# A change to a kernel

A Trainium2 kernel in raw Bass. Each change is traced through the code before it is run; then its result is given, and at the end why.

## The inputs

The reference program's inputs, by name, type and shape:

~~~text
L0_attn_x: float32 [8, 1024, 512]
L0_attn_W1: float32 [512, 3072]
L0_attn_b1: float32 [3072]
L0_attn_W2: float32 [1024, 512]
L0_attn_b2: float32 [512]
L0_attn_init_h: float32 [1024]
L0_ffn_gate_w: float32 [512, 32]
L0_ffn_shared_gate_w: float32 [512, 1024]
L0_ffn_shared_up_w: float32 [512, 1024]
L0_ffn_shared_down_w: float32 [1024, 512]
L0_ffn_routed_gate_w: float32 [32, 512, 1024]
L0_ffn_routed_up_w: float32 [32, 512, 1024]
L0_ffn_routed_down_w: float32 [32, 1024, 512]
~~~

## The kernel

This version passes the check below. Parts that the changes do not touch are left out, as marked.

~~~python
from contextlib import ExitStack
import concourse.bass as bass
from concourse import mybir
ALU = mybir.AluOpType
ACT = mybir.ActivationFunctionType
F32 = mybir.dt.float32
F32R = mybir.dt.float32r
BF16 = mybir.dt.bfloat16
I32 = mybir.dt.int32
U32 = mybir.dt.uint32
AX_X = mybir.AxisListType.X
P = 128
CHUNK = 512
TILES = CHUNK // P
EPS = 1e-5
UNIT = 32
PIECE = 384
SIZES = (8, 10, 12)
class Shapes:
    def __init__(self, x, W1, gate_w, sgw):
        self.B, self.S, self.D = x.shape
        self.T = self.B * self.S
        self.KD = self.D // P
# ... lines 24 to 26 left out
        self.I = sgw.shape[1]
        self.NI = self.I // P
        self.NCH = self.T // CHUNK
        self.NT = self.T // P
        self.NU = self.T // UNIT + self.E * SIZES[0]
        self.MOST = (self.T - 1) // PIECE
        self.ROWS = self.NU * UNIT // P + 1
# ... lines 34 to 45 left out
    def sem(self, name):
        self.sems.append(self.nc.alloc_semaphore(name))
        return self.sems[-1]
def settle(eng, settled):
    eng.sem_inc(settled, 1)
# ... lines 51 to 54 left out
def round_hi(act, hi, raw, done):
    act.activation(hi, raw, ACT.Copy).then_inc(done, 1)
def leave_lo(eng, lo, raw, hi, done):
    eng.tensor_tensor(lo, raw, hi, ALU.subtract).then_inc(done, 1)
def at_least(eng, sem, value):
    if not isinstance(value, int) or value > 0:
        eng.wait_ge(sem, value)
FIRST_PIECE, FIRST_UNIT, FIRST_THIRD, FULL, LAST = range(5)
def shared_sweep(nc, z, x, gate_w, sgw, suw, sdw, xT, xT_dram, xs_dram, ss_dram, onehot, ident, tok_dram,
                 slot, token, plan, b1, b1s, init_h, i0):
    NT, T = z.NT, z.T
    N = NT * z.E
    KD, NI, E, D, I, NCH = z.KD, z.NI, z.E, z.D, z.I, z.NCH
# ... lines 68 to 70 left out
    with ExitStack() as ctx:
        k = Kit(nc, ctx)
        gup = [k.sb(f"gu_{h}", [P, 2, KD, I], F32R) for h in ("hi", "lo")]
        dnp = [k.sb(f"dn_{h}", [P, NI, D], F32R) for h in ("hi", "lo")]
        rt = k.sb("router", [P, KD, 2, E], F32R)
        QC = I // TILES
        y = k.sb("y_sb", [P, 2, D])
        assert 2 * D == KD * QC
# ... lines 79 to 86 left out
        def down_part(n):
            ks = slice(n * NI // TILES, (n + 1) * NI // TILES)
            part(("down", n), [w[:, ks, :] for w in dnp], sdw.rearrange("(k p) d -> p k d", p=P)[:, ks, :])
        part("router", [rt[:, :, n, :] for n in range(2)], gate_w.rearrange("(k p) e -> p k e", p=P))
        for n in range(TILES):
            cols = slice(n * QC, (n + 1) * QC)
# ... lines 93 to 97 left out
        x_in = k.sb("x_in", [P, 2, TILES, D])
        xn = k.sb("xn", [P, TILES, D])
# ... lines 100 to 105 left out
        half = k.sb("half", [P, TILES])
# ... lines 107 to 116 left out
        assert len(pieces) <= 4 and N <= TILES * D
# ... lines 118 to 122 left out
        before = k.sb("before", [P, P], BF16)
# ... lines 124 to 135 left out
        hT = k.sb("hT", [P, 2, NI, CHUNK], F32R)
        psG = [k.ps(f"psG{i}", [P, CHUNK]) for i in range(2)]
        psU = [k.ps(f"psU{i}", [P, CHUNK]) for i in range(2)]
        psY = [k.ps(f"psY{i}", [P, D]) for i in range(2)]
# ... lines 140 to 142 left out
        def turned(c, q):
            if isinstance(c, int) and c == 0 and q > 0:
                return (psG[0], psG[1], psU[0])[q - 1][:].rearrange("p (k t) -> p k t", k=KD)
            return psT[:]
        def late(c):
            return not (isinstance(c, int) and c < 2)
# ... lines 149 to 154 left out
        def by_expert(c):
            if isinstance(c, int) and c == 0:
# ... lines 157 to 161 left out
        assert KD == TILES and D == KD * P and P == KD * 32
# ... lines 163 to 190 left out
        settled = k.sem("settled1")
# ... lines 192 to 207 left out
        y_mm = k.sem("y_mm")
# ... lines 209 to 224 left out
        def weights(c, b, split):
            if isinstance(c, int) and c == 0:
# ... lines 227 to 229 left out
                elif b % 2 == 1:
                    split(("down", b // 2))
        @block.sync
        def _(sp):
# ... lines 234 to 252 left out
            def one(c, j, it, more, more2):
                if more and late(c + 1):
                    quarters(c + 1, 0)
                if more2 and not (isinstance(c, int) and c == 0):
# ... lines 257 to 261 left out
                for q in range(TILES):
# ... lines 263 to 265 left out
                    sp.dma_start(ss_t[c * TILES + q][:, 0:D], y[:, q % 2]).then_inc(y_stored[q % 2], 16)
# ... lines 267 to 293 left out
        def _(pool):
# ... lines 295 to 301 left out
            def prep(c, j, it):
                pool.wait_ge(r0_done, c + 1)
                settle(pool, settled)
                pool.tensor_scalar(vr[:], mv[:, j, :, 1], EPS, None, ALU.add).then_inc(newton, 1)
# ... lines 306 to 308 left out
                pool.tensor_tensor(half[:], vrr[:], r0[:], ALU.mult).then_inc(newton, 1)
                pool.wait_ge(newton, c * 5 + 3)
                settle(pool, settled)
                pool.tensor_scalar(vr[:], half[:], -0.5, 1.5, ALU.mult, ALU.add).then_inc(newton, 1)
# ... lines 313 to 316 left out
            def scale(c, j, it):
# ... lines 318 to 323 left out
                settle(pool, settled)
                for q in range(TILES):
                    pool.tensor_scalar(x_in[:, j, q], x_in[:, j, q], mv[:, j, q, 0:1], rs[:, q:q + 1],
                                       ALU.subtract, ALU.mult).then_inc(xs_done, 1)
# ... lines 328 to 344 left out
        def _(act):
# ... lines 346 to 370 left out
            def h_hi(c, b):
                act.wait_ge(h_done, c * NI + b + 1)
                if b == 0:
                    at_least(act, y_mm, c * TILES)
                act.activation(hT[:, 0, b], h[:, b % 2], ACT.Copy).then_inc(hhi_done, 1)
            def one(c, j, it, more, more2):
                for b in range(NI):
# ... lines 378 to 383 left out
                    if more and turned_after(c, b) is not None:
                        x_hi(*nxt(c, j, it), turned_after(c, b))
                    weights(c, b, hi)
                    if b == 2 and isinstance(c, int) and c == 0:
# ... lines 388 to 391 left out
                for q in range(TILES):
                    act.wait_ge(y_mm, c * TILES + q + 1)
                    at_least(act, y_stored[q % 2], (c * (TILES // 2) + q // 2) * 16)
                    act.activation(y[:, q % 2], psY[q % 2][:], ACT.Copy).then_inc(y_copied, 1)
# ... lines 396 to 408 left out
        def _(dve):
# ... lines 410 to 414 left out
            def stats_of(c, j, it, q):
                if isinstance(c, int) and c == 0:
# ... lines 417 to 422 left out
            def moments(c, j, it):
# ... lines 424 to 426 left out
                settle(dve, settled)
                for q in range(TILES):
                    dve.bn_aggr(mv[:, j, q], stats[:, q]).then_inc(mv_done, 1)
            def normalise(c, j, it):
# ... lines 431 to 435 left out
                for q in range(TILES):
                    if late(c):
                        dve.tensor_scalar(xn[:, q].rearrange("p (a k i) -> p a k i", a=KD, k=KD),
                                          by_quarter(x_in[:, j, q]), mv[:, j, q, 0:1], rstd[:, j, q:q + 1],
                                          ALU.subtract, ALU.mult).then_inc(xn_done, 1)
                        continue
                    dve.tensor_scalar(xn[:, q], x_in[:, j, q], mv[:, j, q, 0:1], rstd[:, j, q:q + 1],
                                      ALU.subtract, ALU.mult).then_inc(xn_done, 1)
# ... lines 444 to 446 left out
            def x_lo(c, j, it, q):
                dve.wait_ge(xhi_done, c * TILES + q + 1)
                sl = slice(q * P, (q + 1) * P)
                if late(c):
                    dve.tensor_tensor(by_block(xT[j][:, 1, :, sl]), turned_quarters(q), by_block(xT[j][:, 0, :, sl]),
                                      ALU.subtract).then_inc(xlo_done, 1)
                    return
                dve.tensor_tensor(xT[j][:, 1, :, sl], turned(c, q), xT[j][:, 0, :, sl], ALU.subtract)\
# ... lines 455 to 460 left out
            def route(c, j, it):
                dve.wait_ge(by_token_done, c + 1)
                at_least(dve, topi_done, c * TILES)
                dve.tensor_reduce(logits[:], by_token.rearrange("p q (h e) -> p q e h", h=2), AX_X, ALU.add)\
# ... lines 465 to 467 left out
                settle(dve, settled)
# ... lines 469 to 472 left out
                settle(dve, settled)
# ... lines 474 to 486 left out
            def h_lo(c, b):
                dve.wait_ge(hhi_done, c * NI + b + 1)
                dve.tensor_tensor(hT[:, 1, b], h[:, b % 2], hT[:, 0, b], ALU.subtract).then_inc(hlo_done, 1)
# ... lines 490 to 494 left out
            def counts(n):
                t0, t1 = pieces[n]
                dve.wait_ge(piece_mm, n + 1)
                dve.tensor_copy(tot[:, :, t0:t1], psY[n % 2][:, 0:(t1 - t0) * E].rearrange("p (t e) -> p e t", e=E))\
                    .then_inc(piece_read, 1)
            def sort(b):
# ... lines 501 to 505 left out
                elif b == 3:
                    dve.wait_ge(piece_read, len(pieces))
                    fl = lambda a: a.rearrange("p e t -> p (e t)")
                    link(dve.tensor_tensor_scan(fl(incl), fl(tot), fl(tot), 0.0, ALU.add, ALU.max))
                elif b == 4:
                    link(dve.tensor_tensor(base, incl, tot, ALU.subtract))
                    link(dve.tensor_tensor(count[:], incl[:, :, NT - 1], base[:, :, 0], ALU.subtract))
                    link(dve.tensor_scalar(count[:], count[:], 1.0, 1.0, ALU.max, ALU.subtract))
# ... lines 514 to 519 left out
                elif b == 5:
                    link(dve.tensor_copy(plan[:, FULL], full_i[:]))
                    link(dve.scalar_tensor_tensor(count[:], plan[:, FULL], -float(PIECE), count[:], ALU.mult, ALU.add))
                    link(dve.tensor_copy(count_i[:], count[:]))
                    link(dve.tensor_single_scalar(last_i[:], count_i[:], UNIT.bit_length() - 1, ALU.arith_shift_right))
                    link(dve.tensor_copy(plan[:, LAST], last_i[:]))
                    link(dve.tensor_scalar(plan[:, LAST], plan[:, LAST], 1.0, float(SIZES[0]), ALU.add, ALU.max))
                    for size, wanted in zip(SIZES[1:], SIZES):
                        for n in range(wanted + 1, size):
                            link(dve.scalar_tensor_tensor(plan[:, LAST], plan[:, LAST], float(n), plan[:, LAST],
                                                          ALU.is_equal, ALU.add))
                    dve.tensor_scalar(amount[:, 0], plan[:, FULL], 1.0, None, ALU.add)
                    dve.scalar_tensor_tensor(amount[:, 1], plan[:, FULL], float(PIECE // UNIT), plan[:, LAST],
                                             ALU.mult, ALU.add)
                    link(dve.scalar_tensor_tensor(amount[:, 2], plan[:, LAST], float(2 * P // UNIT), plan[:, FULL],
                                                  ALU.is_gt, ALU.add))
                    for n in range(3):
                        ins = dve.tensor_tensor_scan(before_next[:, n], amount[:, n], amount[:, n], 0.0, ALU.add, ALU.max)
                    link(ins)
                    link(dve.tensor_tensor(plan[:, 0:3], before_next[:], amount[:], ALU.subtract))
                    link(dve.scalar_tensor_tensor(off[:], plan[:, FIRST_UNIT], float(UNIT), base[:, :, 0],
                                                  ALU.mult, ALU.subtract))
                elif b == 6:
                    for e in range(E):
                        ins = dve.tensor_scalar(base[:, e, :], base[:, e, :], off[:, e:e + 1], None, ALU.add)
                    link(ins)
                elif b == 7:
                    for n, (t0, t1) in enumerate(pieces):
                        dve.wait_ge(piece_mm, len(pieces) + n + 1)
                        dve.tensor_tensor(cand[:, t0:t1], psY[n % 2][:, 0:(t1 - t0) * E].rearrange("p (t e) -> p t e", e=E),
                                          base[:, :, t0:t1].rearrange("p e t -> p t e"), ALU.add).then_inc(piece_read, 1)
                    dve.wait_ge(piece_read, 2 * len(pieces))
            def slots():
                link(dve.tensor_tensor(cand, cand, onehot[:], ALU.mult))
                link(dve.tensor_reduce(slot_f[:], cand, AX_X, ALU.add))
                link(dve.tensor_copy(slot[:], slot_f[:]))
            def one(c, j, it, more, more2):
                for b in range(NI):
# ... lines 558 to 562 left out
                    if b == 2 and isinstance(c, int) and c == 0:
                        route(c, j, it)
                    if more and late(c + 1) and turned_after(c, b + 1) is not None:
                        turn(*nxt(c, j, it), turned_after(c, b + 1))
                    if more and turned_after(c, b) is not None:
                        x_lo(*nxt(c, j, it), turned_after(c, b))
                    weights(c, b, lo)
                    if isinstance(c, int) and c == 0:
# ... lines 571 to 574 left out
                    if more2 and b >= NI - TILES and not (isinstance(c, int) and c == 0):
                        stats_of(*nxt2(c, j, it), b - NI + TILES)
                h_lo(c, NI - 1)
                if more2 and isinstance(c, int) and c == 0:
# ... lines 579 to 604 left out
        def _(pe):
            pe.wait_ge(const_done, 4)
            def transposes(c, j, it, q):
                pe.wait_ge(xn_done, c * TILES + q + 1)
                if not (isinstance(c, int) and c == 0):
# ... lines 610 to 612 left out
                for kb in range(KD):
                    mm = pe.transpose(turned(c, q)[:, kb, :], xn[:, q, kb * P:(kb + 1) * P], ident[:])
                mm.then_inc(xpose_done, 1)
            def router(c, j, it):
                pe.wait_ge(xlo_done, (c + 1) * TILES)
                at_least(pe, by_expert_done, c)
                for kb in range(KD):
                    for a in range(2):
                        mm = pe.matmul(psL[:], rt[:, kb].rearrange("p h e -> p (h e)"), xT[j][:, a, kb, :],
                                       start=(kb == 0 and a == 0), stop=(kb == KD - 1 and a == 1))
                mm.then_inc(logits_mm, 1)
            def turn_logits(c, j, it):
                pe.wait_ge(by_expert_done, c + 1)
                at_least(pe, logits_done, c)
                settle(pe, settled)
                for q in range(TILES):
                    mm = pe.transpose(by_token[:, q, :], by_expert(c)[:, q * P:(q + 1) * P], ident[0:2 * E, 0:2 * E])
                mm.then_inc(by_token_done, 1)
            def sort(b):
                cols = onehot[:].rearrange("p t e -> p (t e)")
                for w, b0, n0 in ((ones, 0, 0), (before, 5, len(pieces))):
                    here = range(2 * (b - b0), min(2 * (b - b0) + 2, len(pieces))) if b0 <= b < b0 + 2 else ()
                    for n in here:
# ... lines 636 to 641 left out
                        pe.matmul(psY[n % 2][:, 0:(t1 - t0) * E], w[:], cols[:, t0 * E:t1 * E],
                                  start=True, stop=True).then_inc(piece_mm, 1)
            def one(c, j, it, more, more2):
                first = isinstance(c, int) and c == 0
                for b in range(NI):
                    cols = slice(b * P, (b + 1) * P)
                    for m, bank, done, freed in ((0, psG[b % 2], g_mm, sg_done), (1, psU[b % 2], u_mm, h_done)):
# ... lines 649 to 651 left out
                        for kb in range(KD):
                            mm = matmul_pairs(pe, bank[:], (gup[0][:, m, kb, cols], gup[1][:, m, kb, cols]),
                                              (xT[j][:, 0, kb, :], xT[j][:, 1, kb, :]), kb == 0, kb == KD - 1)
                        mm.then_inc(done, 1)
# ... lines 656 to 659 left out
                    if more and not late(c + 1) and turned_after(c, b) is not None:
# ... lines 661 to 667 left out
                for q in range(TILES):
                    sl = slice(q * P, (q + 1) * P)
                    at_least(pe, y_copied, c * TILES + q - 1)
                    for kb in range(NI):
                        if q == 0:
                            pe.wait_ge(hlo_done, c * NI + kb + 1)
                            if first and kb % 2 == 0:
                                pe.wait_ge(w_lo, order.index(("down", kb // 2)) + 1)
                        mm = matmul_pairs(pe, psY[q % 2][:], (hT[:, 0, kb, sl], hT[:, 1, kb, sl]),
                                          (dnp[0][:, kb, :], dnp[1][:, kb, :]), kb == 0, kb == NI - 1)
                    mm.then_inc(y_mm, 1)
# ... lines 679 to 684 left out
def recurrence(nc, k, z, place, banks, xT, xT_dram, W1, b1s, W2, b2, i0, ss_dram, slot, token, tok_dram, plan,
               orders, listed, orders_done, lists_done):
    KD, NB, D, B, NCH = z.KD, z.NB, z.D, z.B, z.NCH
    CPS = z.S // CHUNK
    assert CPS == 2 and B >= 2
# ... lines 690 to 695 left out
    w2 = [place(f"w2_{h}", [P, NB, D], 150 + 16 * n, F32R) for n, h in enumerate(("hi", "lo"))]
# ... lines 697 to 708 left out
    b2all = place("b2all", [P, D], 142)
    b2row = place("b2row", [1, D], 144)
    hT = place("rhT", [P, 2, CHUNK], 146, F32R)
    y = place("ry", [P, TILES, D], 182)
# ... lines 713 to 718 left out
    spare = place("raw_spare", [P, TILES, D], 190)
    assert KD * 3 * P <= 3 * D and TILES == 4
# ... lines 721 to 723 left out
    gate, psY = banks[0:4], banks[4:8]
# ... lines 725 to 737 left out
    y_mm, y_done = k.sem("rec_y_mm"), k.sem("rec_y_done")
# ... lines 739 to 743 left out
    settled = k.sem("settled2")
# ... lines 745 to 755 left out
    def sync(sp, after_first, before_last_two, before_last):
# ... lines 757 to 765 left out
        def store(c, place):
            for q in range(TILES):
                sp.wait_ge(y_done, c * TILES + q + 1)
                sp.dma_start(ss_t[place * TILES + q][:, D:2 * D], y[:, q]).then_inc(y_stored[q], 16)
        load_weights(0)
        sp.dma_start(b2row[:], b2.rearrange("(a n) -> a n", a=1)).then_inc(small, 16)
        for kb in range(1, NB):
# ... lines 773 to 790 left out
    def gpsimd(pool, after_first):
# ... lines 792 to 795 left out
        def tail(U, kb):
            pool.wait_ge(scan_done, U + 1)
            settle(pool, settled)
# ... lines 799 to 812 left out
    def scalar(act, in_last):
# ... lines 814 to 816 left out
        def split(U):
            act.wait_ge(scan_done, U + 1)
            act.wait_ge(out_mm, U)
            act.activation(hT[:, 0, :], hs[:], ACT.Copy).then_inc(hi_done, 1)
# ... lines 821 to 828 left out
        def body(u0, seq, first):
            act.preload_act_table_set(SIGMOID_SET)
            for n in range(UPS):
# ... lines 832 to 852 left out
                if isinstance(seq, int) and seq == B - 1 and n == UPS - 5:
# ... lines 854 to 859 left out
    def vector(dve, after_lists, in_last, after_last):
        dve.tensor_scalar(bh5[:], b1s[:, GH * NB:(GH + 1) * NB], 0.5, None, ALU.add).then_inc(consts, 1)
        dve.wait_ge(init_done, 1)
        dve.scalar_tensor_tensor(start[:], i0[:], 0.5, i1[:], ALU.add, ALU.max).then_inc(consts, 1)
        def scan(U, n):
# ... lines 865 to 874 left out
            dve.tensor_tensor_scan(hs[:], pa[:], qb[:], first[:, kb:kb + 1], ALU.mult, ALU.add)\
                .then_inc(scan_done, 1)
        def split(U):
            dve.wait_ge(hi_done, U + 1)
            dve.tensor_tensor(hT[:, 1, :], hs[:], hT[:, 0, :], ALU.subtract).then_inc(lo_done, 1)
        def output(c):
            for q in range(TILES):
                if q < TILES - 1:
                    dve.wait_ge(y_mm, c * (TILES - 1) + q + 1)
# ... lines 884 to 886 left out
                dve.tensor_tensor(y[:, q], psY[q][:], b2all[:], ALU.add).then_inc(y_done, 1)
# ... lines 888 to 895 left out
        dve.tensor_copy(b2all[:], psY[0][:]).then_inc(consts, 1)
# ... lines 897 to 904 left out
        def begin_list():
            dve.wait_ge(rows_set, 3)
            dve.tensor_tensor(last_place[:], plan[0:1, FIRST_PIECE], plan[0:1, FULL], ALU.add)
            dve.tensor_scalar(less[:], plan[0:1, LAST], -1.0, float(SIZES[-1]), ALU.mult, ALU.add)
            dve.memset(piece_expert[:], -1.0)
            listing(dve.memset(piece_less[:], 0.0))
        def list_expert(e):
            dve.scalar_tensor_tensor(piece_expert[:], numbers[:], plan[0:1, FIRST_PIECE, e:e + 1], piece_expert[:],
                                     ALU.is_ge, ALU.add)
            listing(dve.tensor_scalar(piece_this[:], numbers[:], last_place[:, e:e + 1], less[:, e:e + 1],
                                      ALU.is_equal, ALU.mult))
            listing(dve.tensor_tensor(piece_less[:], piece_less[:], piece_this[:], ALU.add))
        def end_list():
            listing(dve.tensor_scalar(piece_less[:], piece_less[:], -1.0, float(SIZES[-1]), ALU.mult, ALU.add))
# ... lines 919 to 921 left out
        def body(u0, seq, first):
            for n in range(UPS):
# ... lines 924 to 929 left out
                dve.scalar_tensor_tensor(lf[:], bank(n, 0)[:], bias(GF, kb), lf[:], ALU.add, ALU.min)\
                    .then_inc(logf_done, 1)
                dve.wait_ge(lni_done, U + 1)
                dve.scalar_tensor_tensor(li[:], bank(n, 1)[:], bias(GI, kb), li[:], ALU.add, ALU.min)\
# ... lines 934 to 938 left out
                dve.tensor_tensor(df[:], li[:], lf[:], ALU.subtract).then_inc(df_done, 1)
                dve.wait_ge(sh_done, U + 1)
                dve.scalar_tensor_tensor(gh[:], bank(n, 2)[:], bh5[:, kb:kb + 1], gh[:], ALU.add, ALU.max)\
# ... lines 942 to 952 left out
                if isinstance(seq, int) and seq == B - 1 and n == UPS - 4:
# ... lines 954 to 962 left out
    def tensor(pe, before_last):
        pe.wait_ge(small, 16)
        pe.wait_ge(rows_set, 1)
        pe.matmul(psY[0][:], one_row[:], b2row[:], start=True, stop=True).then_inc(b2_mm, 1)
        pe.wait_ge(consts, 3)
        def outputs(U, n, c):
            kb = n % NB
            pe.wait_ge(hi_done, U + 1)
            if isinstance(U, int) and U < NB:
# ... lines 972 to 974 left out
            for q in range(TILES):
                for w in w2:
                    pe.matmul(psY[q][:], hT[:, 0, q * P:(q + 1) * P], w[:, kb, :],
                              start=kb == 0 and w is w2[0], stop=False)
            pe.wait_ge(lo_done, U + 1)
            for q in range(TILES):
                mm = pe.matmul(psY[q][:], hT[:, 1, q * P:(q + 1) * P], w2[0][:, kb, :],
                               start=False, stop=kb == NB - 1)
                if kb == NB - 1 and q < TILES - 1:
                    mm.then_inc(y_mm, 1)
            mm.then_inc(out_mm, 1)
        def gate_mm(n, g, third, j, done):
            kb = n % NB
            cols = slice(third * z.DIN + kb * P, third * z.DIN + (kb + 1) * P)
            for kk in range(KD):
                mm = matmul_pairs(pe, bank(n, g)[:], (w1[0][:, kk, cols], w1[1][:, kk, cols]),
                                  (xT[j][:, 0, kk, :], xT[j][:, 1, kk, :]), kk == 0, kk == KD - 1)
            mm.then_inc(done, 1)
# ... lines 993 to 1005 left out
                gate_mm(n, 2, GH, j, h_mm)
                if not (first and n == 0):
                    outputs(U - 1, (n - 1) % UPS, seq * CPS + (n - 1) // NB)
        sequences(pe, body)
        before_last(pe)
        outputs(B * UPS - 1, UPS - 1, NCH - 1)
    UNITS = B * UPS
    freed = {"weights": (h_mm, UNITS), "first xT": (h_mm, UNITS - NB), "scan": (scan_done, UNITS),
             "split": (lo_done, UNITS), "state": (state_done, UNITS), "bank 0": (g_done, UNITS - 1), "bank 1": (logf_done, UNITS),
             "bank 2": (logi_done, UNITS), "bank 3": (g_done, UNITS), "table": (table_written, 16 * z.NT), "outputs": (y_done, NCH * TILES)}
    stored = [(y_stored[q], 16 * NCH) for q in range(TILES)]
    return (sync, gpsimd, scalar, vector, tensor), freed, stored
def recurrent_and_routed(nc, z, base, x, xT, xT_dram, W1, b1s, W2, b2, i0, slot, token, plan,
                         rgw, ruw, rdw, xs_dram, ss_dram, tok_dram, orders, listed, ident, out):
    KD, NI, D, E, T, NU = z.KD, z.NI, z.D, z.E, z.T, z.NU
    GROUPS = PIECE // P
    STEP = P // UNIT
    NQ = NI // 2
    KH = NI // 2
    MOST = z.MOST
    LEAST, MOST_UNITS = SIZES[0], SIZES[-1]
    D0, D1 = NQ, NQ + 1
    PARTS = NQ + 2
# ... lines 1029 to 1035 stand in the diff
        k = Kit(nc, ctx)
        def place(name, shape, kib, dt=F32):
            return nc.alloc_sbuf_tensor_at(name, shape, dt, offset=base + int(kib * 1024))
        banks = [k.ps(f"bank{n}", [P, 512]) for n in range(8)]
        k.sb("region", [P, (198 - 32) * 256])
        orders_done, lists_done = k.sem("orders_done"), k.sem("lists_done")
        programs, freed, stored = recurrence(nc, k, z, place, banks, xT, xT_dram, W1, b1s, W2, b2, i0, ss_dram, slot,
                                             token, tok_dram, plan, orders, listed, orders_done, lists_done)
        recurrence_sync, recurrence_gpsimd, recurrence_scalar, recurrence_vector, recurrence_tensor = programs
        whi = [place(f"whi{q}", [P, 4, 512], at, F32R) for q, at in enumerate((0, 24, 32, 40, 48, 56))]
        wlo = [place(f"wlo{q}", [P, 4, 512], at, F32R) for q, at in enumerate((8, 16, 64, 72, 80, 88))]
        first_raw = [place(f"first_raw{q}", [P, 4, 512], at) for q, at in enumerate((8, 16, 64, 72, 80, 88))]
        xT = place("txT", [P, 2, KD, PIECE], 96, F32R)
        raw = [place(f"raw{n}", [P, 4, 512], at) for n, at in enumerate((108, 116, 134))]
        sg = [place(f"tsg{n}", [P, PIECE], 128 + 1.5 * n) for n in range(2)]
        h = [place(f"th{n}", [P, PIECE], 131 + 1.5 * n) for n in range(2)]
        xr = [place(f"xr{g}", [P, D], 142 + 2 * g) for g in range(GROUPS)]
        yo = [place(f"yo{g}", [P, D], 148 + 2 * g) for g in range(GROUPS)]
        hT = place("thT", [P, 2, NI, PIECE], 154, F32R)
        ss = [place(f"shared_and_s{g}", [P, 2 * D], 178 + 4 * g) for g in range(GROUPS)]
        xg = [place(f"xg{g}", [P, D], 190 + 2 * g) for g in range(GROUPS)]
        places = place("places", [P, NU // UNIT, UNIT], 196, I32)
        harmless = place("harmless", [P, D], 196)
        gather_at = k.sb("gather_at", [P, NU + 16], I32)
        scatter_at = k.sb("scatter_at", [P, NU + 16], I32)
# ... lines 1061 to 1063 left out
        by_block = lambda bank: bank[:].rearrange("p (k t) -> p k t", k=KD)
        psX = by_block(banks[0])
        psG, psU, psY = banks[1:3], banks[3:5], banks[5:8]
        raw_loaded = [k.sem(f"raw_loaded{q}") for q in range(PARTS)]
        whi_done = [k.sem(f"whi_done{q}") for q in range(PARTS)]
        wlo_done = [k.sem(f"wlo_done{q}") for q in range(PARTS)]
        settled = k.sem("settled")
        places_loaded = k.sem("places_loaded")
        table = k.sem("table")
        xg_loaded = [k.sem(f"xg_loaded{g}") for g in range(GROUPS)]
        ss_loaded = [k.sem(f"ss_loaded{g}") for g in range(GROUPS)]
        xr_loaded = [k.sem(f"xr_loaded{g}") for g in range(GROUPS)]
        at_x_done = k.sem("at_x_done")
        at_s_done = k.sem("at_s_done")
        at_out_done = k.sem("at_out_done")
        turned_x = k.sem("turned_x")
        xhi = k.sem("txhi")
        xlo = k.sem("txlo")
        g_mm = k.sem("tg_mm")
        u_mm = k.sem("tu_mm")
        hhi = k.sem("thhi")
        hlo = k.sem("thlo")
        zs_done = [k.sem(f"zs_done{g}") for g in range(GROUPS)]
# ... lines 1087 to 1092 stand in the diff
        y_mm = [k.sem(f"ty_mm{g}") for g in range(GROUPS)]
        z_done = [k.sem(f"z_done{g}") for g in range(GROUPS)]
        out_stored = [k.sem(f"out_stored{g}") for g in range(GROUPS)]
        block = ctx.enter_context(nc.Block())
        def order(eng, what, e, least, most):
            return eng.value_load(orders[0:1, what, bass.ds(e, 1)], min_val=least, max_val=most)
        def unit(u):
            return nc.s_assert_within(u, 0, NU, skip_runtime_bounds_check_because="the units of all experts are NU at most")
        def third(eng, n, there, absent):
            if isinstance(n, int):
                return there() if n > 2 * STEP else absent()
            with eng.If(n > 2 * STEP):
                there()
            with eng.Else():
                absent()
        def by_size(eng, n, body, sizes=SIZES):
            if len(sizes) == 1:
                return body(sizes[0])
            half = len(sizes) // 2
            with eng.If(n < sizes[half]):
                by_size(eng, n, body, sizes[:half])
            with eng.Else():
                by_size(eng, n, body, sizes[half:])
        def experts(eng, piece, own):
            def expert(e, split):
                p = order(eng, FIRST_PIECE, e, 0, E + MOST)
                full = order(eng, FULL, e, 0, MOST)
                n = order(eng, LAST, e, LEAST, MOST_UNITS)
                first = isinstance(e, int) and e == 0
                with eng.If(full > 0):
# ... lines 1123 to 1125 left out
                    with eng.Fori(0, MOST) as i:
                        with eng.If(full > i):
                            piece(p + i, e, MOST_UNITS, False, None)
                piece(p + full, e, n, split, full if first else None)
            eng.wait_ge(orders_done, 1)
            settle(eng, settled)
# ... lines 1132 to 1135 left out
        def own_part(eng, own, q, full):
            with eng.If(full < 1):
# ... lines 1138 to 1140 left out
        def bank_x(p, g):
            return first_turned(g) if isinstance(p, int) and p == 0 else psX
        def raw_of(q, e):
            return first_raw[q][:] if isinstance(e, int) and e == 0 else raw[q % RING][:]
        def part(q, e):
            if q < D0:
                return [w[e].rearrange("(k p) i -> p k i", p=P)[:, :, q * 2 * P:(q + 1) * 2 * P] for w in (rgw, ruw)]
            half = rdw[e].rearrange("(k p) d -> p k d", p=P)[:, (q - D0) * KH:(q - D0 + 1) * KH, :]
            return [half[:, 0:KH // 2], half[:, KH // 2:KH]]
        def pair(tile):
            return tile.rearrange("p k n -> p (k n)").rearrange("p (m k n) -> p m k n", m=2, k=KD)
        def load_part(sp, q, e):
            for m, w in enumerate(part(q, e)):
                dst = pair(raw_of(q, e))[:, m] if q < D0 else raw_of(q, e)[:, 2 * m:2 * m + 2, :]
                sp.dma_start(dst, w).then_inc(raw_loaded[q], 16)
        @block.sync
        def _(sp):
            def read_table(sp):
                sp.wait_ge(*freed["table"])
                for b in range(STEP):
                    runs = tok_dram[b * UNIT:(b + NU) * UNIT].rearrange("(j i r) a -> i j (r a)", i=UNIT, r=UNIT)
                    sp.dma_start(places[b * UNIT:(b + 1) * UNIT], runs).then_inc(places_loaded, 16)
# ... lines 1163 to 1165 left out
            def other_parts(sp):
                sp.wait_ge(*freed["weights"])
                for q in range(1, PARTS):
                    load_part(sp, q, 0)
            recurrence_sync(sp, read_table, first_part, other_parts)
            for q in range(PARTS):
                if q == RING - 1:
                    sp.wait_ge(*freed["split"])
                    sp.wait_ge(*freed["state"])
                elif q >= RING:
                    sp.wait_ge(wlo_done[q - RING], 4)
                sp.wait_ge(whi_done[q], 2)
                load_part(sp, q, 1)
            with sp.Fori(2, E) as e:
                for q in range(PARTS):
                    if q < RING:
                        sp.wait_ge(wlo_done[q + RING], 2 * e)
                    else:
                        sp.wait_ge(wlo_done[q - RING], 2 * e + 2)
                    load_part(sp, q, e)
        HALVES = (slice(0, 2), slice(2, 4))
        def split_hi(act, q, e, halves=(0, 1)):
            for n in halves:
                if n == 0:
                    act.wait_ge(raw_loaded[q], (e + 1) * 32)
                act.activation(whi[q][:, HALVES[n]], raw_of(q, e)[:, HALVES[n]], ACT.Copy).then_inc(whi_done[q], 1)
        def split_lo(dve, q, e, halves=(0, 1)):
            for n in halves:
                dve.wait_ge(whi_done[q], 2 * e + n + 1)
                dve.tensor_tensor(wlo[q][:, HALVES[n]], raw_of(q, e)[:, HALVES[n]], whi[q][:, HALVES[n]], ALU.subtract)\
                    .then_inc(wlo_done[q], 1)
        @block.gpsimd
        def _(pool):
            def fetch(dst, src, at, done):
                pool.indirect_dma_start(out=dst, out_offset=None, in_=src,
                                        in_offset=bass.IndirectOffsetOnAxis(ap=at, axis=0)).then_inc(done, 16)
            def index(at, g, rows=P):
                return at[0:rows, g * STEP:g * STEP + 1]
# ... lines 1204 to 1214 left out
            settle(pool, settled)
            def gathers(p, u, nxt):
                for g in range(GROUPS):
                    pool.wait_ge(xg_loaded[g], (p + 1) * 16)
                settle(pool, settled)
# ... lines 1220 to 1222 left out
                settle(pool, settled)
                for g in range(GROUPS):
                    fetch(xg[g][:], xs_dram, index(at_x, g), xg_loaded[g])
                for done, count in stored:
                    pool.wait_ge(done, count)
                pool.tensor_copy(at_s[:], gather_at[:, bass.ds(u, WIDE)]).then_inc(at_s_done, 1)
                pool.wait_ge(at_s_done, p + 1)
                settle(pool, settled)
                for g in range(GROUPS):
                    fetch(ss[g][:], ss_dram, index(at_s, g), ss_loaded[g])
                    fetch(xr[g][:], x_rows, index(at_s, g), xr_loaded[g])
            def targets(p, u, third):
                for g in range(GROUPS):
                    pool.wait_ge(out_stored[g], ((p, p, third)[g] + 1) * 16)
                settle(pool, settled)
                pool.tensor_copy(at_out[:], scatter_at[:, bass.ds(u, WIDE)]).then_inc(at_out_done, 1)
                pool.wait_ge(at_out_done, p + 1)
                pool.sem_inc(yo_free, 1)
            def scatter(p, g, rows):
                pool.wait_ge(yo_done[g], p + 1)
                settle(pool, settled)
                pool.indirect_dma_start(
                    out=out_rows, out_offset=bass.IndirectOffsetOnAxis(ap=index(at_out, g, rows), axis=0),
                    in_=yo[g][0:rows], in_offset=None, bounds_check=T - 1, oob_is_err=False).then_inc(out_stored[g], 16)
            def scatters(p, n):
                for g in range(2):
                    scatter(p, g, P)
                if isinstance(n, int):
                    return scatter(p, 2, P)
                with pool.If(n > 2 * STEP):
                    by_size(pool, n, lambda size: scatter(p, 2, size * UNIT - 2 * P), SIZES[1:])
            def landed(p):
                for g in range(GROUPS):
                    pool.wait_ge(ss_loaded[g], (p + 1) * 16)
                    pool.wait_ge(xr_loaded[g], (p + 1) * 16)
                settle(pool, settled)
            def expert(e):
                p = order(pool, FIRST_PIECE, e, 0, E + MOST)
                u = order(pool, FIRST_UNIT, e, 0, NU)
                third = order(pool, FIRST_THIRD, e, 0, E + MOST)
                full = order(pool, FULL, e, 0, MOST)
                n = order(pool, LAST, e, LEAST, MOST_UNITS)
                SIZE = MOST_UNITS
                with pool.If(full > 0):
                    with pool.Fori(0, MOST) as i:
                        with pool.If(full > i):
                            at = unit(u + i * SIZE)
                            gathers(p + i, at, unit(u + (i + 1) * SIZE))
                            targets(p + i, at, third + i)
# ... lines 1272 to 1275 left out
                targets(p + full, at, third + full)
                scatters(p + full, n)
                landed(p + full)
                return p + full + 1, third + full, n
            with pool.Fori(0, E - 1) as e:
                expert(e)
            total, third, n = expert(E - 1)
            for g in range(GROUPS):
                pool.wait_ge(xg_loaded[g], (total + 1) * 16)
            for g in range(2):
                pool.wait_ge(out_stored[g], (total + 1) * 16)
            settle(pool, settled)
            with pool.If(n > 2 * STEP):
                pool.wait_ge(out_stored[2], (third + 2) * 16)
                settle(pool, settled)
            pool.wait_ge(out_stored[2], (third + 1) * 16)
            settle(pool, settled)
            pool.memset(at_out[:], 0).then_inc(at_out_done, 1)
        def turned(g):
            return slice(g * P, (g + 1) * P)
        @block.scalar
        def _(act):
# ... lines 1298 to 1303 left out
            act.sem_inc(sg_done, 2)
# ... lines 1305 to 1308 left out
            def piece(p, e, n, split, full):
# ... lines 1310 to 1313 left out
                def h_hi(b):
                    act.wait_ge(h_done, p * NI + b + 3)
                    if b < KH:
                        act.wait_ge(d0_mm, p * 2 + 2)
                    else:
                        for g in range(GROUPS):
                            act.wait_ge(y_mm[g], p + 1)
                    act.activation(hT[:, 0, b], h[b % 2][:], ACT.Copy).then_inc(hhi, 1)
                def hi(q, halves=(0, 1)):
                    if split:
                        if halves[0] == 1:
                            pass
                        elif q < D0:
                            act.wait_ge(u_mm, p * NI + 2 * q + 2)
                        elif q == D0:
                            act.wait_ge(d0_mm, p * 2 + 4)
                        else:
                            for g in range(GROUPS):
                                act.wait_ge(y_mm[g], p + 2)
                        split_hi(act, q, e + 1, halves)
                first = full is not None
# ... lines 1335 to 1357 left out
                hi(D0)
                def gated(g):
                    act.wait_ge(z_done[g], p + 2)
                    act.activation(yo[g][:], yo[g][:], ACT.Silu).then_inc(zs_done[g], 1)
                gated(0)
                gated(1)
                third(act, n, lambda: gated(2), lambda: act.sem_inc(zs_done[2], 1))
# ... lines 1365 to 1367 left out
        def _(dve):
            def x_lo(p, g):
                dve.wait_ge(xhi, p * GROUPS + g + 1)
                dve.tensor_tensor(xT[:, 1, :, turned(g)], bank_x(p, g), xT[:, 0, :, turned(g)], ALU.subtract)\
# ... lines 1372 to 1374 left out
            def tables(dve):
                dve.wait_ge(places_loaded, 16 * STEP)
                dve.transpose(scatter_at[:, 0:NU], places[:].rearrange("p j r -> p (j r)")).then_inc(table, 1)
                dve.memset(gather_at[:, NU:NU + 16], 0).then_inc(table, 1)
                dve.memset(scatter_at[:, NU:NU + 16], T).then_inc(table, 1)
                dve.wait_ge(table, 3)
                dve.tensor_scalar(gather_at[:, 0:NU], scatter_at[:, 0:NU], T - 1, None, ALU.min).then_inc(table, 1)
            def tokens(dve):
                dve.wait_ge(*freed["scan"])
                dve.sem_inc(h_done, 1)
                for g in range(GROUPS):
                    x_lo(0, g)
                own(1)
            recurrence_vector(dve, tables, lambda dve: own(0), tokens)
            dve.wait_ge(*freed["outputs"])
            dve.sem_inc(h_done, 1)
            for g in range(GROUPS):
                dve.sem_inc(z_done[g], 1)
            for q in range(2, NQ - 1):
                own(q)
            def piece(p, e, n, split, full):
                first = full is not None
# ... lines 1397 to 1409 stand in the diff
                    dve.wait_ge(yo_free, p + 1)
                    dve.tensor_tensor(yo[g][:], psY[g][:], ss[g][:, 0:D], ALU.add).then_inc(z_done[g], 1)
                def result(g):
                    dve.wait_ge(zs_done[g], p + 1)
                    dve.tensor_tensor(yo[g][:], yo[g][:], ss[g][:, D:2 * D], ALU.mult).then_inc(zm_done[g], 1)
                    dve.wait_ge(zm_done[g], p + 1)
                    dve.wait_ge(xr_loaded[g], (p + 1) * 16)
# ... lines 1417 to 1422 stand in the diff
                    if first and b in (0, 2, 4):
# ... lines 1424 to 1429 stand in the diff
                    lo(1)
                    x_lo(p + 1, 2)
                    lo(2)
                    lo(NQ - 1)
                else:
                    lo(NQ - 1, (0,))
                    x_lo(p + 1, 1)
                    lo(NQ - 1, (1,))
                    x_lo(p + 1, 2)
                lo(D0)
                def absent():
                    dve.sem_inc(z_done[2], 1)
# ... lines 1442 to 1448 stand in the diff
                result(0)
                result(1)
                third(dve, n, last, absent)
                lo(D1)
            experts(dve, piece, own)
        @block.tensor
        def _(pe):
            def turn_x(p, g):
                pe.wait_ge(xg_loaded[g], (p + 1) * 16)
                at_least(pe, xlo, p * GROUPS + g)
                for kb in range(KD):
                    mm = pe.transpose(psX[:, kb, :], xg[g][:, kb * P:(kb + 1) * P], ident[:])
                mm.then_inc(turned_x, 1)
            def passed_x(p, g):
                pe.wait_ge(xlo, p * GROUPS + g)
                pe.sem_inc(turned_x, 1)
            def first_turns(pe):
                for g in range(GROUPS):
                    pe.wait_ge(xg_loaded[g], 16)
                    pe.wait_ge(*freed[("bank 0", "bank 2", "bank 3")[g]])
                    for kb in range(KD):
                        mm = pe.transpose(first_turned(g)[:, kb, :], xg[g][:, kb * P:(kb + 1) * P], ident[:])
                    mm.then_inc(turned_x, 1)
            recurrence_tensor(pe, first_turns)
            pe.sem_inc(d0_mm, 2)
            for g in range(GROUPS):
                pe.sem_inc(y_mm[g], 1)
            pe.wait_ge(*freed["bank 1"])
            pe.wait_ge(orders_done, 1)
            pe.wait_ge(lists_done, 2)
            settle(pe, settled)
            def up_part(p, e, n):
                N = n * UNIT
                def up(b, m, bank, done):
                    q, cols = b // 2, slice(b % 2 * P, b % 2 * P + P)
                    for kb in range(KD):
                        mm = matmul_pairs(pe, bank[b % 2][:, 0:N],
                                          [pair(w[q][:])[:, m, kb, cols] for w in (whi, wlo)],
                                          [xT[:, a, kb, 0:N] for a in range(2)], kb == 0, kb == KD - 1)
                    mm.then_inc(done, 1)
                for b in range(NI):
                    if b % 2 == 0:
                        pe.wait_ge(wlo_done[b // 2], 2 * e + 2)
                    pe.wait_ge(sg_done, p * NI + b + 1)
                    up(b, 0, psG, g_mm)
                    pe.wait_ge(h_done, p * NI + b + 1)
# ... lines 1495 to 1500 stand in the diff
                    b = half * KH + kb
                    for a, w in ((0, whi), (0, wlo), (1, whi)):
                        mm = pe.matmul(psY[g][:], hT[:, a, b, g * P:(g + 1) * P], w[q][:, kb, :],
                                       start=b == 0 and a == 0 and w is whi, stop=b == NI - 1 and a == 1)
                return mm
            total = order(pe, FIRST_PIECE, E - 1, 0, E + MOST) + order(pe, FULL, E - 1, 0, MOST) + 1
            with pe.Fori(0, E + MOST) as p:
                with pe.If(total > p):
                    e = pe.value_load(listed[0:1, 0, bass.ds(p, 1)], min_val=0, max_val=E - 1)
                    n = pe.value_load(listed[0:1, 1, bass.ds(p, 1)], min_val=LEAST, max_val=MOST_UNITS)
                    pe.wait_ge(xlo, (p + 1) * GROUPS)
                    by_size(pe, n, lambda size: up_part(p, e, size))
                    pe.wait_ge(wlo_done[D0], 2 * e + 2)
                    pe.wait_ge(hlo, p * NI + KH)
                    pe.wait_ge(z_done[0], p + 1)
                    down(0, 0)
                    turn_x(p + 1, 1)
# ... lines 1518 to 1531 stand in the diff
    xs_dram = nc.dram_tensor("xs_dram", [z.T, z.D], F32).ap()
    ss_dram = nc.dram_tensor("ss_dram", [z.T, 2 * z.D], F32).ap()
    tok_dram = nc.dram_tensor("tok_dram", [z.ROWS * P, 1], I32).ap()
    with ExitStack() as ctx:
        k = Kit(nc, ctx)
        ident = k.sb("ident", [P, P])
        b1s = k.sb("b1s", [P, 3 * z.NB])
        i0 = k.sb("init_h_by_channel", [P, z.NB])
        slot = k.sb("slot", [P, z.NT], I32)
        token = k.sb("token", [P, z.NT], I32)
        plan = k.sb("plan", [P, 5, z.E])
        orders = k.sb("orders", [1, 5, z.E], I32)
        listed = k.sb("listed", [1, 2, z.E + z.MOST + 1], I32)
        base = (nc.sbuf_base + 31) // 32 * 32
        xT = [k.sb(f"xT{j}", [P, 2, z.KD, CHUNK], F32R) for j in range(2)]
        assert nc.sbuf_base == base + 32 * 1024
        with nc.sbuf_tensor("onehot", [P, z.NT, z.E], BF16) as onehot:
            shared_sweep(nc, z, x, gate_w, sgw, suw, sdw, xT, xT_dram, xs_dram, ss_dram, onehot, ident,
                         tok_dram, slot, token, plan, b1, b1s, init_h, i0)
        recurrent_and_routed(nc, z, base, x, xT, xT_dram, W1, b1s, W2, b2, i0, slot, token, plan,
                             rgw, ruw, rdw, xs_dram, ss_dram, tok_dram, orders, listed, ident, out)
_INS = ["L0_attn_x", "L0_attn_W1", "L0_attn_b1", "L0_attn_W2", "L0_attn_b2", "L0_attn_init_h",
# ... lines 1554 to 1569 left out
~~~

## The check

Each version is built for the chip and then run in the instruction-level simulator with its race detector on. The run must end, and the outputs must be finite and agree with the reference within bounds. A version can fail by a data race, a semaphore race, a deadlock, NaN or inf, wrong values, a read of memory that it has not written, or a refusal by the build. The simulator fills memory that was never written with NaN and refuses most reads of bytes that still belong to an earlier tile.

## Change 1, to the kernel above

~~~diff
--- before.py
+++ after.py
@@ -1029,7 +1029,7 @@
     RING = 3
     OWN = (NQ - 1, D0, D1)
     WIDE = (GROUPS - 1) * STEP + 1
-    assert NI == 8 and PARTS == 2 * RING and NU % UNIT == 0 and NU <= D
+    assert SIZES[1] * UNIT == 2 * P + P // 2 and NI == 8 and PARTS == 2 * RING and NU % UNIT == 0 and NU <= D
     x_rows = x.rearrange("b s d -> (b s) d")
     out_rows = out.rearrange("b s d -> (b s) d")
     with ExitStack() as ctx:
@@ -1087,6 +1087,8 @@
         zm_done = [k.sem(f"zm_done{g}") for g in range(GROUPS)]
         yo_done = [k.sem(f"yo_done{g}") for g in range(GROUPS)]
         yo_free = k.sem("yo_free")
+        beside = k.sem("remainder_beside")
+        half_summed = k.sem("half_summed")
         sg_done = k.sem("tsg_done")
         h_done = k.sem("th_done")
         d0_mm = k.sem("td0_mm")
@@ -1397,13 +1399,33 @@
                 def h_mul(b):
                     dve.wait_ge(sg_done, p * NI + b + 3)
                     dve.wait_ge(u_mm, p * NI + b + 1)
+                    if b >= 1:
+                        dve.wait_ge(hlo, p * NI + b)
+                    if b >= 2:
+                        dve.wait_ge(beside, p * NI + b - 1)
                     dve.tensor_tensor(h[b % 2][:], sg[b % 2][:], psU[b % 2][:, 0:PIECE], ALU.mult).then_inc(h_done, 1)
+                def remainder_beside(b):
+                    if isinstance(n, int):
+                        return dve.sem_inc(beside, 1)
+                    with dve.If(n < MOST_UNITS):
+                        few = slice(2 * P, 2 * P + P // 2)
+                        dve.tensor_tensor(hT[:, 0, b, 2 * P + P // 2:3 * P], h[b % 2][:, few], hT[:, 0, b, few],
+                                          ALU.subtract).then_inc(beside, 1)
+                    with dve.Else():
+                        dve.sem_inc(beside, 1)
                 def h_lo(b):
                     dve.wait_ge(hhi, p * NI + b + 1)
                     dve.tensor_tensor(hT[:, 1, b], h[b % 2][:], hT[:, 0, b], ALU.subtract).then_inc(hlo, 1)
                 def lo(q, halves=(0, 1)):
                     if split:
                         split_lo(dve, q, e + 1, halves)
+                def total_packed():
+                    dve.wait_ge(y_mm[2], p + 2)
+                    dve.wait_ge(ss_loaded[2], (p + 1) * 16)
+                    dve.wait_ge(yo_free, p + 1)
+                    dve.tensor_tensor(yo[2][0:P // 2], psY[2][0:P // 2], ss[2][0:P // 2, 0:D], ALU.add)\
+                        .then_inc(half_summed, 1)
+                    dve.tensor_tensor(yo[2][0:P // 2], psY[2][P // 2:P], yo[2][0:P // 2], ALU.add).then_inc(z_done[2], 1)
                 def total(g):
                     dve.wait_ge(y_mm[g], p + 2)
                     dve.wait_ge(ss_loaded[g], (p + 1) * 16)
@@ -1417,6 +1439,8 @@
                     dve.tensor_tensor(yo[g][:], yo[g][:], xr[g][:], ALU.add).then_inc(yo_done[g], 1)
                 for b in range(NI):
                     h_mul(b)
+                    if b >= 1:
+                        remainder_beside(b - 1)
                     if b == NI - 1:
                         x_lo(p + 1, 0)
                     h_lo(b)
@@ -1424,6 +1448,9 @@
                         own_part(dve, own, OWN[b // 2], full)
                     if not first and b >= 2:
                         lo(b // 2 - 1, (b % 2,))
+                dve.wait_ge(hlo, p * NI + NI)
+                settle(dve, settled)
+                remainder_beside(NI - 1)
                 if first:
                     lo(0)
                     x_lo(p + 1, 1)
@@ -1442,7 +1469,8 @@
                     dve.sem_inc(zm_done[2], 1)
                     dve.sem_inc(yo_done[2], 1)
                 def last():
-                    total(2)
+                    by_size(dve, n, lambda size: total(2) if size == MOST_UNITS else total_packed(), SIZES[1:])\
+                        if not isinstance(n, int) else total(2)
                     result(2)
                 total(0)
                 total(1)
@@ -1495,6 +1523,21 @@
                     up(b, 1, psU, u_mm)
                     if b == NI - 2:
                         turn_x(p + 1, 0)
+            def packed(p, half):
+                q = D0 + half
+                pe.wait_ge(beside, p * NI + (half + 1) * KH)
+                for kb in range(KH):
+                    b = half * KH + kb
+                    for w in (whi, wlo):
+                        mm = pe.matmul(psY[2][:], hT[:, 0, b, 2 * P:3 * P], w[q][:, kb, :],
+                                       start=b == 0 and w is whi, stop=b == NI - 1 and w is wlo)
+                return mm
+            def down_third(p, n, half, done):
+                with pe.If(n > 2 * STEP):
+                    by_size(pe, n, lambda size: (down(half, 2) if size == MOST_UNITS else packed(p, half)).then_inc(done, 1),
+                            SIZES[1:])
+                with pe.Else():
+                    pe.sem_inc(done, 1)
             def down(half, g):
                 q = D0 + half
                 for kb in range(KH):
@@ -1518,14 +1561,14 @@
                     pe.wait_ge(z_done[1], p + 1)
                     down(0, 1).then_inc(d0_mm, 1)
                     pe.wait_ge(z_done[2], p + 1)
-                    third(pe, n, lambda: down(0, 2).then_inc(d0_mm, 1), lambda: pe.sem_inc(d0_mm, 1))
+                    down_third(p, n, 0, d0_mm)
                     ahead = pe.value_load(listed[0:1, 1, bass.ds(p + 1, 1)], min_val=LEAST, max_val=MOST_UNITS)
                     third(pe, ahead, lambda: turn_x(p + 1, 2), lambda: passed_x(p + 1, 2))
                     pe.wait_ge(wlo_done[D1], 2 * e + 2)
                     pe.wait_ge(hlo, p * NI + NI)
                     for g in range(2):
                         down(1, g).then_inc(y_mm[g], 1)
-                    third(pe, n, lambda: down(1, 2).then_inc(y_mm[2], 1), lambda: pe.sem_inc(y_mm[2], 1))
+                    down_third(p, n, 1, y_mm[2])
 def moe_recurrent_kernel(nc, x, W1, b1, W2, b2, init_h, gate_w, sgw, suw, sdw, rgw, ruw, rdw, out):
     z = Shapes(x, W1, gate_w, sgw)
     xT_dram = nc.dram_tensor("xT_dram", [z.NCH, P, 2, z.KD, CHUNK], F32).ap()
~~~

### Trace

1. The hunks in order:
   - The assert gains `SIZES[1] * UNIT == 2 * P + P // 2`.
   - Two semaphores are added, `beside` and `half_summed`.
   - `h_mul` gains waits on `hlo` and `beside`.
   - `remainder_beside` writes columns 320:384 of `hT[:, 0, b]`.
   - `total_packed` writes `yo[2][0:64]` twice from `psY[2]`.
   - The piece loop calls `remainder_beside(b - 1)`, and after the loop a wait, a settle and `remainder_beside(NI - 1)`.
   - `last` picks `total` or `total_packed`.
   - PE gains `packed` and `down_third`, which replace two `third` calls and touch `psY[2]`, `d0_mm` and `y_mm[2]`.

2. Assert and names. `SIZES[1]` is 10, so 10*32 = 320 = 256 + 64, which is true. Both semaphores are made in the same Kit before the blocks. `down_third` names `down`, defined below it, but it runs only after both exist. No SBUF tile is added.

3. Arithmetic of the packing. For n = 10 the third group has 64 tokens.
   - Columns 256:320 of `hT[:, 0, b]` hold hi, and columns 320:384 get `h - hi`, which is lo.
   - The stationary operand `hT[:, 0, b, 2 * P:3 * P]` then gives output rows 0–63 = hi·(whi+wlo) and rows 64–127 = lo·(whi+wlo).
   - Adding the two halves gives the product with one more small term, lo·wlo. The values agree.

4. Does the write to columns 320:384 collide with `h_lo(b)`, which reads all of `hT[:, 0, b]`?
   - Trip b = 1: `h_mul(1)` waits `hlo >= p*8+1`, so `h_lo(0)` has completed, then `remainder_beside(0)` runs.
   - Trip b = 5: the wait is `hlo >= p*8+5`, which covers `h_lo(4)` before `remainder_beside(4)`.
   - Last: `dve.wait_ge(hlo, p * NI + NI)` precedes `remainder_beside(7)`.
   - The hi data it reads was covered by the `hhi` wait in `h_lo`. This access is ordered.

5. Is `h[b % 2]` overwritten while the remainder reads it? `h_mul(2)` waits `beside >= p*8+1`, the increment of `remainder_beside(0)`, before it writes `h[0]`. `h_mul(7)` waits p*8+6, the increment of `remainder_beside(5)`, which reads `h[1]`. In the next piece `h_mul(0)` and `h_mul(1)` follow the reads of `h[0]` and `h[1]` on the same in-order queue, and `h_mul(1)` first waits for the new piece's `h_lo(0)`. Since `remainder_beside(7)` is earlier in that FIFO, only `h_mul(0)` has no new wait, and the remainder on `h[0]` is number 6, far behind it. That is covered by the post-loop wait `hlo >= p*8+8`, because `h_lo(7)` is later in the queue than `remainder_beside(6)`.

6. Counts of `beside`. Each piece adds 8, one per b, by an engine increment or by `sem_inc` in the other branch. `packed(p, 0)` waits p*8+4 and `packed(p, 1)` waits p*8+8. Could a sequencer increment of the next piece overtake the engine increment of number 7? The next piece's first `sem_inc(beside)` comes after the wait on that piece's `h_lo(0)`, later in DVE's FIFO than remainder 7. The wait therefore means what it says. DVE does not wait for anything that `packed` yields before it makes these eight, so no cycle appears.

7. Can ACT overwrite `hT[:, 0, b]` while `packed` reads it? `h_hi` for b < 4 waits `d0_mm >= p*2+2`. `down_third(p, n, 0, d0_mm)` makes one increment on each path, attached to the last matmul when there is one. For b >= 4 it waits all `y_mm[g] >= p+1`, and `down_third(..., y_mm[2])` makes one. The old totals are kept. For n = 8 the columns written are not read by PE.

8. PSUM group. `packed` starts at b = 0 with whi and stops at b = 7 with wlo. The start clears the bits of all four quadrants of the `psY[2]` bank, since 128 partitions are written. PE waits `z_done[2] >= p+1` before the first half. In `total_packed` only the second instruction increments `z_done[2]`, after both reads of `psY[2]`. `dve.wait_ge(y_mm[2], p + 2)` keeps DVE out of the bank until PE finishes.

9. Operands of the second add. `psY[2][P // 2:P]` starts at partition 64, and `yo[2][0:P // 2]` starts at 0. Only one input is PSUM and one SBUF; the comparison of start partitions which the Trainium skill's VectorE page describes concerns SBUF inputs. The shapes are both 64 by D. This is legal.

10. Rows 64–127 of `yo[2]` are no longer written by the total, yet `gated(2)` and `result(2)` process all 128. `yo[2]` lies at 152 KiB, inside `w2_hi` (150 to 166), whose bytes the recurrence wrote. They hold finite data, and `scatter` sends `size * UNIT - 2 * P` = 64 rows, so they do not reach the output.

11. Now the two adds of `total_packed` against each other. The first writes `yo[2][0:P // 2]` and does `.then_inc(half_summed, 1)`. The very next instruction on DVE is
   `dve.tensor_tensor(yo[2][0:P // 2], psY[2][P // 2:P], yo[2][0:P // 2], ALU.add)`.
   It reads the bytes just written. Who waits on `half_summed`? In the printed lines it appears only in its creation and in this increment, so no wait does. The three waits stand before the first add.

12. Does the queue order close it? The Trainium skill's VectorE page says that the DRAIN does not make a same-engine read-after-write safe, and that a semaphore or an intervening operation is needed. Nothing intervenes here. The neighbouring code has the required form: `result(g)` increments `zm_done[g]` and then does `dve.wait_ge(zm_done[g], p + 1)` before it reads `yo[g]` back. The page's model of held instructions would delay the second add on the chip, as its PSUM input starts in quadrant 2 while the first add's started in 0. That is a timing model rather than a semaphore, and a detector that orders accesses by semaphores has no edge here.

13. Is the path reached? A last piece of 257 to 320 tokens gives n = 10, a sixth of the remainders modulo 384. With `listed` covering several experts, such a piece is likely. `dve.If(n < 12)` under `n > 8` then runs `total_packed`.

14. Weighing. The packing, the `beside` protocol and the PSUM group close. The unordered write and read of `yo[2][0:64]` by adjacent DVE instructions does not, because `half_summed` is never waited on. The forecast is a data race reported at the first piece of 10 units; the remaining doubt lies in whether the test's routing gives such a piece and in the detector's view of held instructions.

Verdict before the run: it fails with a data race (chance of passing: 12 in 100).

### Result

The version failed with a data race.

~~~text
RaceCondition: Single-core race (core 0)
READ(yo2_4355) without proper synchronization with prior op WRITE(yo2_4355) which is DVE instruction #2142, but this READ is only synchronized with DVE instructions through #2140.
Prior Instruction I-9852 : DVE TensorTensor wait:S[yo_free]>=R[DVE_tmp_9787] out=[dt.float32@yo2_4355_set:[[512, 64], [1, 512]]] in=[dt.float32@bank7_set:[[512, 64], [1, 512]], dt.float32@shared_and_s2_4359_set:[[1024, 64], [1, 512]]] op=AluOpType.add  update:S[half_summed]++1
Current Instruction I-9853 : DVE TensorTensor out=[dt.float32@yo2_4355_set:[[512, 64], [1, 512]]] in=[dt.float32@bank7_set+32768:[[512, 64], [1, 512]], dt.float32@yo2_4355_set:[[512, 64], [1, 512]]] op=AluOpType.add  update:S[z_done2]++1
~~~

## Trying a fix

Steps 11 and 12 found this fault: `WRITE(yo2_4355)` is DVE instruction #2142, the add in I-9852 that increments `half_summed`, and I-9853 reads it back with DVE ordered only through #2140. A wait on `half_summed` for `p + 1` is needed, with one increment per piece on every path.

~~~diff
--- before.py
+++ after.py
@@ -1426,6 +1426,9 @@
                     dve.tensor_tensor(yo[2][0:P // 2], psY[2][0:P // 2], ss[2][0:P // 2, 0:D], ALU.add)\
                         .then_inc(half_summed, 1)
+                    dve.wait_ge(half_summed, p + 1)
                     dve.tensor_tensor(yo[2][0:P // 2], psY[2][P // 2:P], yo[2][0:P // 2], ALU.add).then_inc(z_done[2], 1)
                 def total(g):
+                    if g == 2:
+                        dve.sem_inc(half_summed, 1)
                     dve.wait_ge(y_mm[g], p + 2)
                     dve.wait_ge(ss_loaded[g], (p + 1) * 16)
@@ -1466,4 +1469,5 @@
                 lo(D0)
                 def absent():
+                    dve.sem_inc(half_summed, 1)
                     dve.sem_inc(z_done[2], 1)
                     dve.sem_inc(zm_done[2], 1)
~~~

The second add now starts only after the first has completed. Each piece takes exactly one of `total_packed`, `total(2)` and `absent`, so `half_summed` stands at p before piece p and the wait for `p + 1` can neither pass early nor block. All increments and the wait are on DVE in program order. The remaining risk is a fault behind this one, in the counts of `beside` or in the packed matmuls, which close when traced. Chance of passing: 85 in 100.

The patched version read memory that it had not written, or went out of bounds.

~~~text
RuntimeError: Attempt to read data for sbuf tensor yo2_4355 (id: 115) accessed memory that's potentially conflicting with
  - w2_hi_4310 (line 1038, 
~~~

### A second try, on top of the first

The run shows that the reported race is gone and that another fault, hidden by it, now appears. The message, cut after `line 1038, `, says that a read of `yo2_4355` touches bytes still held by `w2_hi_4310`. `yo[2]` lies at 152 KiB, inside `w2_hi` at 150 to 166. In `total_packed` both adds write only `yo[2][0:P // 2]`, yet `gated(2)` and `result(2)` read `yo[2][:]`, all 128 rows. When no earlier piece has written rows 64 to 127, they still belong to the recurrence. Step 10 counted them as finite data, which does not make the tile own them. A repair can write them before `z_done[2]` rises. The first add can cover all rows: `packed` fills all 128 partitions of `psY[2]`, and the gather fills all of `ss[2]`. Narrowing both readers would need branches on two engines.

~~~diff
--- before.py
+++ after.py
@@ -1424,5 +1424,5 @@
                     dve.wait_ge(ss_loaded[2], (p + 1) * 16)
                     dve.wait_ge(yo_free, p + 1)
-                    dve.tensor_tensor(yo[2][0:P // 2], psY[2][0:P // 2], ss[2][0:P // 2, 0:D], ALU.add)\
+                    dve.tensor_tensor(yo[2][:], psY[2][:], ss[2][:, 0:D], ALU.add)\
                         .then_inc(half_summed, 1)
                     dve.wait_ge(half_summed, p + 1)
~~~

Every row of `yo[2]` is now written before ACT reads it, and rows 0 to 63 keep their sum, since the second add still folds in the upper half. Rows 64 to 127 hold finite values which the 64-row scatter leaves out. The waits on `y_mm[2]`, `ss_loaded[2]` and `yo_free` already cover the wider access, and no count changes. The doubt left is a further fault in the paths after this read, such as the final counts or values. Chance of passing: 86 in 100.

The patched version passed the check.

The pass confirms both mends together: the wait gives the second add its order, and the wider first add means that no reader of `yo[2]` meets bytes of `w2_hi`. The patch cures the race. Rows 64 to 127 are now summed too, though never scattered. The last hunk ran only on top of the first try, and the patched version was not run on a chip.

## Why change 1 failed

The deciding rule is in the Trainium skill's VectorE page: queue order alone does not make a same-engine read-after-write safe. Before the change, `total(2)` was a single add whose result `gated(2)` read behind `z_done[2]` and `result(2)` behind `zs_done[2]`, so no such pair existed.

The second fault falls under the check's rule that most reads of bytes which still belong to an earlier tile are refused, whether or not they are finite or reach the output. Before the change, `total(2)` wrote all 128 rows of `yo[2]` ahead of `gated(2)` and `result(2)`.

On a chip, the same page's model for trn2 holds the second add until the first has finished, because its PSUM input starts in quadrant 2 and the first's in quadrant 0. By that model only the checker objects; this was not run on a chip.

The trace in hindsight. Steps 11 and 12 decided the first result and hold. Step 10 is incomplete: it calls the old `w2_hi` bytes in rows 64 to 127 of `yo[2]` harmless because they are finite and are not scattered, but ownership is what the check tests. The first result could not show this, since the run stopped at the second add of `total_packed`, before that piece's `gated(2)`. Step 14, which named the missing wait as the one thing left open, therefore counted one fault too few. The results settle step 13's doubt, since the packed path was reached, and step 14's, since the checker does not count held instructions as order.

To carry over. When a change splits one vector operation into two that pass a result through the same SBUF rows, look for a wait between them that passes only once the first has completed, and keep the count of its semaphore right on every branch. When a change narrows a write, check that every later reader of the tile is narrowed too, or that the remaining rows are still written; finite bytes left by an earlier tile are not enough.
